# A change to a kernel

A Trainium2 kernel in Tile for eight cores. Each change is traced through the code before it is run; then its result is given, and at the end why.

## The inputs

From the reference program:

~~~python
kernel_name = 'mk_adaln_d1_jaxref_r4_ee35c0'
~~~

The reference program's inputs, by name, type and shape, before any split over the cores:

~~~text
L0_attn_x: bfloat16 [2, 2048, 256]
L0_attn_Wq: bfloat16 [256, 1024]
L0_attn_Wk: bfloat16 [256, 1024]
L0_attn_Wv: bfloat16 [256, 1024]
L0_attn_Wo: bfloat16 [1024, 256]
L0_ffn_g1: bfloat16 [256]
L0_ffn_g2: bfloat16 [256]
L0_ffn_Wq: bfloat16 [256, 256]
L0_ffn_Wkc: bfloat16 [64, 256]
L0_ffn_Wvc: bfloat16 [64, 256]
L0_ffn_Wo: bfloat16 [256, 256]
L0_ffn_Wr: bfloat16 [8, 256]
L0_ffn_expert_bias: bfloat16 [8]
L0_ffn_sW1: bfloat16 [256, 256]
L0_ffn_sW2: bfloat16 [256, 256]
L0_ffn_sW3: bfloat16 [256, 256]
L0_ffn_eW1: bfloat16 [8, 256, 256]
L0_ffn_eW2: bfloat16 [8, 256, 256]
L0_ffn_eW3: bfloat16 [8, 256, 256]
L0_c: bfloat16 [2, 256]
L0_wmod: bfloat16 [256, 1536]
~~~

## The kernel

This version passes the check below. Parts that the changes do not touch are left out, as marked.

~~~python
from contextlib import ExitStack
import numpy as np
import ml_dtypes
import concourse.bass as bass
import concourse.tile as tile
from concourse import mybir
from concourse.libnrt import PhysicalAddress, get_dma_mask_from_physical, logical_to_physical_core_id
from concourse.kernels.custom_comms.mesh import tile_mesh_allgather_device
DT = mybir.dt
F32, BF, F16 = DT.float32, DT.bfloat16, DT.float16
AF = mybir.ActivationFunctionType
ALU = mybir.AluOpType
AX = mybir.AxisListType
GROUPS = [list(range(8))]
SAME = all(
    logical_to_physical_core_id(lg, n, trn_type="TRN2") == logical_to_physical_core_id(lg, n + 2, trn_type="TRN2")
    for lg in range(128)
    for n in range(2)
)
ALL = ("core_a", "core_b", "hbm")
def input_shard_spec():
    return {
        "L0_c": ("core_a", None),
        "L0_ffn_eW1": (ALL, None, None),
        "L0_ffn_eW2": (ALL, None, None),
        "L0_ffn_eW3": (ALL, None, None),
    }
def _tables():
    key = np.arange(128)[:, None]
    qry = np.arange(64)[None, :]
    band = np.where((key >= qry) & (key <= qry + 64), 0.0, -1e30).astype(np.float32)
    bt = np.concatenate([band.T, band.T], 0)
    masks = np.tile(bt[None, :, None, :], (8, 1, 8, 1))
    for r in (0, 4):
        masks[r, :, 0, :64] = -1e30
    return masks.reshape(8 * 128, 1024).astype(ml_dtypes.bfloat16)
def kernel(tc, ins, outs):
    nc = tc.nc
    out = outs[0]
    PS = bass.MemoryType.PSUM
# ... lines 41 to 48 left out
    with ExitStack() as ctx:
        per = ctx.enter_context(tc.tile_pool(name="per", bufs=1))
        T = lambda name, shape, d: per.tile(shape, d, name=name)
# ... lines 52 to 111 left out
        wrT = T("wrT", [128, 2, 8], BF)
        g32 = T("g32", [128, 2, 2], F32)
        modB = T("modB", [128, 4, 256], F32)
        modC = T("modC", [128, 4], F32)
        x1 = T("x1", [128, 4, 256], F32)
        X = T("X", [128, 4, 256], F32)
# ... lines 118 to 123 left out
        npre = T("npre", [128, 8], F32)
        nc.gpsimd.tensor_tensor(npre[:, 0:1], nhalf[:, 0:1], nhalf[:, 0:1], ALU.mult)
        eye2 = T("eye2", [128, 64], BF)
        den1 = T("den1", [128, 8, 8], F32)
        ones = T("ones", [128, 1], F32)
        nc.vector.memset(ones[:], 1.0)
        FIVE = [mybir.EngineType.PE, mybir.EngineType.Activation, mybir.EngineType.DVE, mybir.EngineType.Pool, mybir.EngineType.SP]
        def in_range(den, n):
            tot = T(f"tot{n}", [128, 1], F32)
            cnt = T(f"cnt{n}", [1, 1], DT.int32)
            def local():
                ok = T(f"ok{n}", [128, n], F32)
                nc.vector.tensor_scalar(ok[:], den, 1e-25, None, ALU.is_ge)
                nc.vector.scalar_tensor_tensor(ok[:], den, 1e30, ok[:], ALU.is_le, ALU.mult)
                nc.vector.reduce_sum(tot[:], ok[:], axis=AX.X)
            def total(pf):
                nc.tensor.matmul(pf, tot[:], ones[:], start=True, stop=True)
                return lambda: nc.vector.tensor_scalar(cnt[:], pf, 128.0 * n - 0.5, None, ALU.is_le)
            return cnt, local, total
        def rsqrt(o, var, eps, w):
            n = var.shape[-1]
            l = w.tile([128, 8], F32, name="lnv")
            nc.vector.tensor_scalar_add(l[:, 0:n], var, eps)
            nc.gpsimd.tensor_tensor(o, l[:, 0:n], nhalf[:, 0:n], ALU.pow)
        kv_mine = T("kv_mine", [128, 1284], BF)
        kv_rest = T("kv_rest", [128, 3, 1284], BF)
        fence = T("fence", [128, 1], F32)
        nc.vector.memset(fence[:], 0.0)
        v16 = kv_mine[:, 1024:1284].bitcast(F16).rearrange("p (j d) -> p j d", d=65)
        def kv_exchange():
            with tc.collective(replica_groups=GROUPS, shared_outs=[kv_rest[:], fence[:]], sems=2) as cc:
                arrived, passed = cc.sems
                met = cc.remote_sem_update_broadcast(passed).ins
                for arm in tc.SwitchCoreId([mybir.EngineType.Pool], n=256 if SAME else 512):
                    rank = arm.logical % 8
                    mine = logical_to_physical_core_id(arm.logical, arm.node_id_4, trn_type="TRN2")
                    free = 0xFFFF
                    for d in (1, 2, 3):
                        mate = (rank // 4) * 4 + (rank + d) % 4
                        ph = logical_to_physical_core_id(arm.logical - rank + mate, arm.node_id_4, trn_type="TRN2")
                        ok = get_dma_mask_from_physical(mine, ph) & free
                        use = sum(1 << e for e in [e for e in range(16) if ok >> e & 1][:5])
                        assert bin(use).count("1") == 5
                        free &= ~use
                        pa = PhysicalAddress.from_phys(ph)
                        cc.remote_dma(
                            kv_rest[:, 3 - d, :], kv_mine[:], remote_sem=arrived, pid=pa.pnc, routing_id=pa.rid,
                            dma_engine_mask=use,
                        )
                cc.wait_inc(arrived, 15, acquire=[kv_rest[:]])
                cc.wait_inc(passed, met.remote_sem_inc(), acquire=[fence[:]])
        ENG = {mybir.EngineType.PE, mybir.EngineType.Activation, mybir.EngineType.DVE}
        with (
            tc.tile_pool(name="w1", bufs=2) as wk,
            tc.tile_pool(name="pA", bufs=1, space=PS) as pp,
            tc.tile_pool(name="a1", bufs=1) as a1,
            tc.manual_schedule(engines=ENG),
        ):
            two = lambda t: pp.tile([128, 2, 512], F32, name=t)
            one = lambda t: pp.tile([128, 512], F32, name=t)
            if True:
                warm = wk.tile([128, 1], F32, name="warm")
                nc.scalar.activation(warm[:], shift2[:], AF.Exp)
                st = wk.tile([128, 5, 6], F32, name="st")
                mv = wk.tile([128, 5, 2], F32, name="mv")
                nc.vector.memset(mv[:], 1.0)
                rs = wk.tile([128, 5], F32, name="rs")
                c32 = wk.tile([128, 2], F32, name="c32")
                s32 = wk.tile([128, 2], F32, name="s32")
                s3 = wk.tile([128, 2, 3], BF, name="s3")
                nc.vector.tensor_copy(c32[:], cT[:])
                nc.scalar.activation(s32[:], c32[:], AF.Exp, scale=-1.0)
                gate = [
                    lambda: nc.vector.tensor_scalar_add(s32[:], s32[:], 1.0),
                    lambda: nc.vector.reciprocal(s32[:], s32[:]),
                    lambda: nc.vector.tensor_mul(s32[:], s32[:], c32[:]),
                    lambda: nc.vector.tensor_copy(s3[:, :, 0], s32[:]),
                    lambda: nc.vector.tensor_sub(s32[:], s32[:], s3[:, :, 0]),
                    lambda: nc.vector.tensor_copy(s3[:, :, 1], s32[:]),
                    lambda: nc.vector.tensor_sub(s32[:], s32[:], s3[:, :, 1]),
                    lambda: nc.vector.tensor_copy(s3[:, :, 2], s32[:]),
                ]
                for j in (1, 2, 3, 4, 0):
# ... lines 207 to 218 left out
                sB = a1.tile([128, 2, 3, 128], BF, name="sB")
                nc.gpsimd.tensor_copy(sB[:], s3[:].unsqueeze(3).to_broadcast([128, 2, 3, 128]))
                pc = one("tr")
                for q in range(4):
                    for k in range(2):
                        nc.tensor.matmul(
                            pc[:, 4 * q : 4 * q + 3], wmod[:, k, q * 128 : q * 128 + 128], s3[:, k, :],
                            start=(k == 0), stop=(k == 1),
                        )
                xn = a1.tile([128, 5, 256], F32, name="xn")
                h32 = xn[:].rearrange("p a b -> p (a b)")[:, 0:1152].rearrange("p (k n) -> p k n", k=2)
                h_hi = a1.tile([128, 2, 576], BF, name="h_hi")
                h_lo = a1.tile([128, 2, 576], BF, name="h_lo")
                hp = [two("A"), two("B")]
                for j in (1, 2, 3, 4, 0):
                    n = 128 if j < 4 else 64
                    nc.vector.tensor_scalar(
                        xn[0:n, j, :], x_u[0:n, j, :], mv[0:n, j, 0:1], rs[0:n, j : j + 1], ALU.subtract, ALU.mult
                    )
                    for k in range(2):
# ... lines 239 to 243 left out
                for k in range(2):
                    flat = hp[k][:].rearrange("p a b -> p (a b)")[:, 0:576]
                    nc.scalar.activation(
                        h32[:, k, :], flat, AF.Identity, scale=modC[:, 2 + k : 3 + k], bias=modC[:, k : k + 1]
                    )
                    nc.vector.tensor_copy(h_hi[:, k, :], h32[:, k, :])
                    nc.vector.tensor_sub(h_lo[:, k, :], h32[:, k, :], h_hi[:, k, :])
                nc.gpsimd.memset(v16[:, :, 64:65], 1.0)
                v_hi = a1.tile([128, 5, 16, 65], BF, name="v_hi")
                v_lo = a1.tile([128, 5, 16, 64], BF, name="v_lo")
                vo_hi = a1.tile([128, 4, 16, 65], BF, name="vo_hi")
                vo_lo = a1.tile([128, 4, 16, 64], BF, name="vo_lo")
                nc.gpsimd.memset(v_hi[:, :, :, 64:65], 1.0)
                for j in range(5):
                    n = 128 if j < 4 else 64
# ... lines 259 to 271 left out
                for j in range(4):
# ... lines 273 to 275 left out
                    nc.sync.dma_start(out=vo_lo[64:128, j], in_=v_lo[0:64, j + 1])
                nc.gpsimd.tensor_copy(g32[:], g12[:])
                ew_mine = a1.tile([128, 3, 2, 256], BF, name="ew_mine")
                def transpose_w(dst, src):
                    pt = pp.tile([128, 2, 256], BF, name="tr")
                    for a in range(2):
                        for b in range(2):
                            nc.tensor.transpose(
                                pt[:, b, a * 128 : a * 128 + 128], src[:, a, b * 128 : b * 128 + 128], idb[:]
                            )
                    nc.vector.tensor_copy(dst, pt[:])
                def transpose_small():
                    pt = pp.tile([128, 2, 256], BF, name="tr")
                    for b in range(2):
                        nc.tensor.transpose(pt[:, b, 0:128], kvraw[:, b * 128 : b * 128 + 128], idb[:])
                        nc.tensor.transpose(pt[:, b, 128:136], wr_raw[:, b * 128 : b * 128 + 128], idb[0:8, 0:8])
                    nc.vector.tensor_copy(wkT[:, :, 0:64], pt[:, :, 0:64])
                    nc.vector.tensor_copy(wkT[:, :, 64:128], pt[:, :, 0:64])
                    nc.vector.tensor_copy(wvT[:], pt[:, :, 64:128])
                    nc.vector.tensor_copy(wrT[:], pt[:, :, 128:136])
                nc.gpsimd.tensor_copy(eye2[0:64, :], idb[0:64, 0:64])
                nc.gpsimd.tensor_copy(eye2[64:128, :], idb[64:128, 64:128])
                fill = [lambda m=m: transpose_w(ew_mine[:, m], eraw[:, m]) for m in range(3)]
                fill += [lambda m=m: transpose_w(swT[:, m], sraw[:, m]) for m in range(5)] + [transpose_small]
                Q, K, PT, OT = {}, {}, {}, {}
                def proj(p):
                    cs = slice(p * 128, p * 128 + 128)
                    pq = one("pq")
                    i = 0
# ... lines 305 to 318 left out
                    q_hi = wk.tile([128, 512], BF, name="q_hi")
                    q_lo = wk.tile([128, 512], BF, name="q_lo")
                    nc.scalar.copy(q_hi[:], pq[:])
                    nc.vector.tensor_sub(q_lo[:], pq[:], q_hi[:])
                    k_hi = wk.tile([128, 576], BF, name="k_hi")
                    k_lo = wk.tile([128, 576], BF, name="k_lo")
# ... lines 325 to 328 left out
                def scores(p):
                    (q_hi, q_lo), (k_hi, k_lo) = Q[p], K[p]
                    S = two("B")
                    for b in range(8):
                        bs = slice(b * 64, b * 64 + 64)
                        ks = slice(b * 64, b * 64 + 128)
                        for ti in range(4):
                            for a in range(2):
                                r = slice(64 * a, 64 * a + 64)
                                lhs, rhs = (
                                    (maskT[r, b, :], eye2[r, :]),
# ... lines 340 to 346 left out
                    P = wk.tile([128, 2, 512], F32, name="P")
                    nc.scalar.activation(P[:], S[:], AF.Exp, scale=0.125)
                    split_p(p, P)
                def split_p(p, P, n=512):
                    P_hi = P[:].rearrange("p a b -> p (a b)").bitcast(BF).rearrange("p (a b t) -> p a b t", a=2, t=2)[:, :, :, 1]
                    P_lo = wk.tile([128, 2, 512], BF, name="P_lo")
                    nc.gpsimd.tensor_sub(P_lo[:, :, 0:n], P[:, :, 0:n], P_hi[:, :, 0:n])
                    PT[p] = (P_hi, P_lo)
                def av(p):
                    P_hi, P_lo = PT[p]
                    O = two("C")
                    for a in range(2):
                        h = 2 * p + a
                        for b2 in range(4):
                            for ti in range(3):
                                for par in range(2):
                                    b = 2 * b2 + par
                                    vh = (vo_hi if par else v_hi)[:, b2, h, :]
                                    vl = (vo_lo if par else v_lo)[:, b2, h, :]
                                    r = slice(64 * par, 64 * par + 64)
                                    bs = slice(b * 64, b * 64 + 64)
                                    lhs, rhs = ((P_hi, vh), (P_hi, vl), (P_lo, vh))[ti]
                                    w = 64 if ti == 1 else 65
# ... lines 370 to 374 left out
                    rd = wk.tile([128, 2, 4, 1], F32, name="rd")
# ... lines 376 to 378 left out
                    o32 = wk.tile([128, 4, 2, 64], F32, name="o32")
# ... lines 380 to 384 left out
                def otr(p):
                    pt2 = one("tr")
                    for i in range(4):
                        nc.tensor.transpose(
                            pt2[:, i * 128 : i * 128 + 128], OT[p][:, i].rearrange("p a d -> p (a d)"), id32[:]
                        )
                    nc.scalar.copy(oT_hi[:, p, :], pt2[:])
                    nc.vector.tensor_sub(oT_lo[:, p, :], pt2[:], oT_hi[:, p, :])
                def exact_attention1():
# ... lines 394 to 400 left out
                    with tc.For_i(0, 2, 1) as w:
                        for dst, src in zip(hh, (h_hi, h_lo)):
                            nc.gpsimd.tensor_copy(dst, src[:, :, bass.ds(w * 256, 320)])
                        nc.gpsimd.tensor_copy(
                            mk.rearrange("p b n -> p (b n)"),
                            maskT[:].rearrange("p b n -> p (b n)")[:, bass.ds(w * 512, 512)],
                        )
                        with tc.For_i(0, 8, 1) as u:
                            for dst, src, d in ((ve_h, v_hi, 65), (ve_l, v_lo, 64), (vo_h, vo_hi, 65), (vo_l, vo_lo, 64)):
                                for j in range(2):
                                    nc.gpsimd.tensor_copy(
                                        dst[:, j].rearrange("p h d -> p (h d)"),
                                        flat(src[:])[:, bass.ds(w * (32 * d) + u * (2 * d) + j * 16 * d, 2 * d)],
# ... lines 414 to 422 left out
                            q_hi = wk.tile([128, 512], BF, name="q_hi")
                            q_lo = wk.tile([128, 512], BF, name="q_lo")
                            k_hi = wk.tile([128, 576], BF, name="k_hi")
                            k_lo = wk.tile([128, 576], BF, name="k_lo")
# ... lines 427 to 429 left out
                            S = two("B")[:, 0, :].rearrange("p (b n) -> p b n", b=4)
                            for b in range(4):
                                bs, ks = slice(b * 64, b * 64 + 64), slice(b * 64, b * 64 + 128)
                                for ti in range(4):
                                    for a in range(2):
                                        r = slice(64 * a, 64 * a + 64)
                                        lhs, rhs = (
                                            (eye2[r, :], mk[r, b, :]),
# ... lines 438 to 444 left out
                            nm = wk.tile([128, 4], F32, name="nm")
                            nc.vector.reduce_max(nm[:], S, axis=AX.X)
                            nc.vector.tensor_scalar(nm[:], nm[:], -0.125, None, ALU.mult)
                            E = wk.tile([128, 2, 512], F32, name="P")[:, 0, :].rearrange("p (b n) -> p b n", b=4)
                            tp = two("C")[:, 0, :].rearrange("p (b n) -> p b n", b=4)
                            for b in range(4):
                                nc.scalar.activation(E[:, b], S[:, b], AF.Exp, scale=0.125, bias=nm[:, b : b + 1])
                                nc.tensor.transpose(tp[:, b], E[:, b], id32[:])
                            P = wk.tile([128, 2, 512], F32, name="P")
# ... lines 454 to 459 left out
                            O = two("A")
                            for a in range(2):
                                for b2 in range(2):
                                    for ti in range(3):
                                        for par in range(2):
                                            vh = (vo_h if par else ve_h)[:, b2, a, :]
                                            vl = (vo_l if par else ve_l)[:, b2, a, :]
                                            r = slice(64 * par, 64 * par + 64)
                                            bs = slice((2 * b2 + par) * 64, (2 * b2 + par) * 64 + 64)
                                            lhs, rhs = ((P_hi, vh), (P_hi, vl), (P_lo, vh))[ti]
                                            nc.tensor.matmul(
# ... lines 471 to 474 left out
                            rd = wk.tile([128, 2, 4, 1], F32, name="rd")
                            nc.vector.reciprocal(rd[:, :, 0:2], Ov[:, :, :, 64:65])
                            o32 = wk.tile([128, 4, 2, 64], F32, name="o32")
# ... lines 478 to 489 left out
                def modulation_rows():
# ... lines 491 to 503 left out
                    for s in (0, 3):
                        sg = wk.tile([128, 256], F32, name="sg")
                        nc.vector.tensor_scalar(sg[:], modB[:, s, :], 0.0, 2.0, ALU.is_ge, ALU.mult)
                        nc.scalar.activation(modB[:, s, :], modB[:, s, :], AF.Abs)
                        nc.vector.tensor_scalar(modB[:, s, :], modB[:, s, :], 0.25, None, ALU.max)
                        nc.vector.scalar_tensor_tensor(
                            modB[:, s, :], sg[:], -1.0, modB[:, s, :], ALU.add, ALU.mult
                        )
                Wo_px = {}
                def wo(p):
                    if p == 0:
                        Wo_px[0] = two("A")
                    for i in range(4):
                        for t, oo in enumerate((oT_hi, oT_lo)):
                            nc.tensor.matmul(
                                Wo_px[0][:, i // 2, (i % 2) * 256 : (i % 2) * 256 + 256],
                                oo[:, p, i * 128 : i * 128 + 128], aWo[:, p, :],
                                start=(p == 0 and t == 0 and i % 2 == 0), stop=(p == 7 and t == 1),
                                skip_group_check=True,
                            )
# ... lines 524 to 544 left out
            if True:
                mv2 = a1.tile([128, 4, 2], F32, name="mv2")
                st2 = a1.tile([128, 4, 6], F32, name="st2")
                ms = a1.tile([128, 4], F32, name="ms")
                rs2 = a1.tile([128, 4], F32, name="rs2")
                rs3 = a1.tile([128, 4], F32, name="rs3")
                n_hi = a1.tile([128, 2, 512], BF, name="n_hi")
                n_lo = a1.tile([128, 2, 512], BF, name="n_lo")
                xr = [xn[:, i, :] for i in range(4)]
                np_ = []
                def ln_a(i):
                    px = Wo_px[0][:, i // 2, (i % 2) * 256 : (i % 2) * 256 + 256]
                    nc.vector.tensor_mul(x1[:, i, :], px, modB[:, 0, :])
                    nc.gpsimd.tensor_add(x1[:, i, :], x1[:, i, :], x_t[:, i, :])
                def ln_a2(i):
                    nc.vector.bn_stats(st2[:, i, :], x1[:, i, :])
                    nc.vector.bn_aggr(mv2[:, i, :], st2[:, i, :])
                    rsqrt(rs2[:, i : i + 1], mv2[:, i, 1:2], 1e-5, wk)
                def ln_b(i):
                    t = wk.tile([128, 256], F32, name="lt")
                    nc.vector.scalar_tensor_tensor(
                        t[:], x1[:, i, :], mv2[:, i, 0:1], modB[:, 2, :], ALU.subtract, ALU.mult
                    )
                    nc.vector.scalar_tensor_tensor(
                        X[:, i, :], t[:], rs2[:, i : i + 1], modB[:, 1, :], ALU.mult, ALU.add
                    )
                    junk = wk.tile([128, 256], F32, name="junk")
                    nc.scalar.activation(
                        junk[:], X[:, i, :], AF.Square, scale=1.0 / 16.0, accum_out=ms[:, i : i + 1]
                    )
                def ln_c(i):
                    rsqrt(rs3[:, i : i + 1], ms[:, i : i + 1], 1e-6, wk)
                def ln_d(i):
                    nc.scalar.activation(xr[i], X[:, i, :], AF.Copy, scale=rs3[:, i : i + 1])
                    for k in range(2):
                        nc.tensor.transpose(
                            np_[k][:, i * 128 : i * 128 + 128], xr[i][:, k * 128 : k * 128 + 128], id32[:]
                        )
                def proj2(dst, w, cols):
                    i = 0
                    for hh in (n_hi, n_lo):
                        for k in range(2):
                            nc.tensor.matmul(dst, w[:, k, cols], hh[:, k, :], start=(i == 0), stop=(i == 3))
                            i += 1
                bad1, local1, total1 = in_range(den1[:].rearrange("p a b -> p (a b)"), 64)
                def to_n():
                    np_[:] = [one("pq"), one("tr")]
                    wo(5)
                    wo(6)
                    otr(7)
                    wo(7)
                    for i in range(9):
                        for d, step in enumerate((ln_a, ln_a2, ln_b, ln_c, ln_d)):
                            if 0 <= i - d < 4:
                                step(i - d)
                        if i == 5:
                            local1()
                        if i == 6:
                            last1 = total1(two("B")[0:1, 0, 0:1])
                        if i == 7:
                            last1()
                    for k in range(2):
                        nc.scalar.activation(n_hi[:, k, :], np_[k][:], AF.Copy, scale=g32[:, 0, k : k + 1])
                        nc.vector.scalar_tensor_tensor(
                            n_lo[:, k, :], np_[k][:], g32[:, 0, k : k + 1], n_hi[:, k, :], ALU.mult, ALU.subtract
                        )
                def to_kv():
                    pk2 = one("pq")
                    proj2(pk2[:], wkT, slice(0, 128))
                    pv2 = two("C")
                    for j in range(4):
                        i = 0
                        for hh in (n_hi, n_lo):
                            for k in range(2):
                                nc.tensor.matmul(
                                    pv2[:, 0, j * 64 : j * 64 + 64], hh[:, k, j * 128 : j * 128 + 128], wvT[:, k, :],
                                    start=(i == 0), stop=(i == 3),
                                )
                                i += 1
                    for c0, c1 in ((0, 128), (128, 512)):
                        nc.scalar.copy(kv_mine[:, c0:c1], pk2[:, c0:c1])
                        nc.vector.tensor_sub(kv_mine[:, 512 + c0 : 512 + c1], pk2[:, c0:c1], kv_mine[:, c0:c1])
                    nc.scalar.copy(v16[:, :, 0:64], pv2[:, 0, 0:256].rearrange("p (j d) -> p j d", d=64))
                def exact_ln():
                    oof = [t[:].rearrange("p a n -> p (a n)") for t in (oT_hi, oT_lo)]
                    x1f, Xf, xtf = (t[:].rearrange("p i d -> p (i d)") for t in (x1, X, x_t))
                    with tc.For_i(0, 4, 1) as i:
                        cs, ts = bass.ds(i * 256, 256), bass.ds(i * 128, 128)
                        px = two("C")
                        n = 0
                        for p in range(8):
                            for oo in oof:
                                nc.tensor.matmul(
                                    px[:, 0, 0:256], oo[:, bass.ds(i * 128 + p * 512, 128)], aWo[:, p, :],
                                    start=(n == 0), stop=(n == 15),
                                )
                                n += 1
                        xs = wk.tile([128, 256], F32, name="lt")
                        nc.vector.tensor_mul(xs[:], px[:, 0, 0:256], modB[:, 0, :])
                        nc.vector.tensor_add(xs[:], xs[:], xtf[:, cs])
                        nc.gpsimd.tensor_copy(x1f[:, cs], xs[:])
                        nc.vector.bn_stats(st2[:, 0, :], xs[:])
                        nc.vector.bn_aggr(mv2[:, 0, :], st2[:, 0, :])
                        rsqrt(rs2[:, 0:1], mv2[:, 0, 1:2], 1e-5, wk)
                        nc.vector.scalar_tensor_tensor(
                            xs[:], xs[:], mv2[:, 0, 0:1], modB[:, 2, :], ALU.subtract, ALU.mult
                        )
                        nc.vector.scalar_tensor_tensor(
                            xs[:], xs[:], rs2[:, 0:1], modB[:, 1, :], ALU.mult, ALU.add
                        )
                        nc.gpsimd.tensor_copy(Xf[:, cs], xs[:])
                        junk = wk.tile([128, 256], F32, name="junk")
                        nc.scalar.activation(junk[:], xs[:], AF.Square, scale=1.0 / 16.0, accum_out=ms[:, 0:1])
                        rsqrt(rs3[:, 0:1], ms[:, 0:1], 1e-6, wk)
                        nc.vector.tensor_scalar(xs[:], xs[:], rs3[:, 0:1], None, ALU.mult)
                        pn = one("tr")
                        for k in range(2):
                            nc.tensor.transpose(pn[:, k * 128 : k * 128 + 128], xs[:, k * 128 : k * 128 + 128], id32[:])
                        for k in range(2):
                            pk_, gk = pn[:, k * 128 : k * 128 + 128], g32[:, 0, k : k + 1]
                            nc.scalar.activation(n_hi[:, k, ts], pk_, AF.Copy, scale=gk)
                            nc.vector.scalar_tensor_tensor(
                                n_lo[:, k, ts], pk_, gk, n_hi[:, k, ts], ALU.mult, ALU.subtract
                            )
                to_n()
                redo1 = nc.values_load(bad1[0:1, 0:1], engines=FIVE, min_val=0, max_val=1)
                with tc.If(redo1 > 0):
                    exact_attention1()
                    exact_ln()
                q2_hi = T("q2_hi", [128, 2, 512], BF)
                q2_lo = T("q2_lo", [128, 2, 512], BF)
                for m in range(2):
                    pq2 = two("AB"[m])
                    proj2(pq2[:, 0, :], swT[:, 3], slice(m * 128, m * 128 + 128))
                    nc.scalar.copy(q2_hi[:, m, :], pq2[:, 0, :])
                    nc.vector.tensor_sub(q2_lo[:, m, :], pq2[:, 0, :], q2_hi[:, m, :])
                to_kv()
                kv_exchange()
        late = ctx.enter_context(tc.tile_pool(name="late", bufs=1))
        L_ = lambda name, shape, d: late.tile(shape, d, name=name)
        o2 = L_("o2", [128, 2, 4, 128], F16)
        X2 = L_("X2", [128, 4, 256], F32)
        R = L_("R", [128, 4, 256], F32)
        xfT = L_("xfT", [128, 2, 512], F16)
        xfl = L_("xfl", [128, 2, 512], F16)
        combT = L_("combT", [8, 512], BF)
        id16 = L_("id16", [128, 128], F16)
        efull = L_("efull", [128, 16], F32)
        nc.gpsimd.tensor_copy(id16[:], idb[:])
        nc.gpsimd.memset(efull[:], float(np.e))
        res = [L_(f"res{h}", [128, 512], BF) for h in range(2)]
        gat = [L_(f"gat{h}", [128, 8, 512], BF) for h in range(2)]
        den2 = L_("den2", [128, 2, 8], F32)
        def to_first(h):
            with tc.collective(replica_groups=GROUPS, shared_outs=[gat[h][:], fence[:]], sems=2) as cc:
                arrived, passed = cc.sems
                met = cc.remote_sem_update_broadcast(passed).ins
                for arm in tc.SwitchCoreId([mybir.EngineType.Pool], n=256 if SAME else 512):
                    phys = lambda r: logical_to_physical_core_id(
                        arm.logical - arm.logical % 8 + r, arm.node_id_4, trn_type="TRN2"
                    )
                    masks = [get_dma_mask_from_physical(phys(r), phys(0)) for r in range(8)]
                    rank = arm.logical % 8
                    pa = PhysicalAddress.from_phys(phys(0))
                    cc.remote_dma(
                        gat[h][:, rank, :], res[h][:], remote_sem=arrived, pid=pa.pnc, routing_id=pa.rid,
                        dma_engine_mask=masks[rank],
                    )
                    if rank == 0:
                        cc.wait_inc(arrived, sum(bin(m).count("1") for m in masks), acquire=[gat[h][:]])
                cc.wait_inc(passed, met.remote_sem_inc(), acquire=[fence[:]])
        KV = [kv_mine[:, :]] + [kv_rest[:, d, :] for d in range(3)]
        of = out.rearrange("b s d -> (b s) d").rearrange("(r i p) d -> p r i d", i=4, p=128)
        with (
            tc.tile_pool(name="w2", bufs=4) as wk,
            tc.tile_pool(name="wg", bufs=1) as wg,
            tc.tile_pool(name="pg", bufs=2, space=PS) as pg,
        ):
            gl = lambda shape, d: pg.tile(shape, d, name="gl")
            def glue(h):
                hs = slice(h * 256, h * 256 + 256)
                hi = slice(2 * h, 2 * h + 2)
                g = {}
                t = lambda name, shape, d=F32: wg.tile(shape, d, name=name)
                def s0():
                    pt = gl([128, 2, 2, 128], F16)
                    for i in range(2):
                        for k in range(2):
                            nc.tensor.transpose(pt[:, i, k, :], o2[:, k, 2 * h + i, :], id16[:])
                    g["oT"] = t("oT", [128, 2, 2, 128], F16)
                    nc.vector.tensor_copy(g["oT"][:], pt[:])
                def s1():
                    px = gl([128, 2, 256], F32)
                    for i in range(2):
# ... lines 739 to 744 left out
                    for i in range(2):
                        junk = t("junk", [128, 256])
                        nc.scalar.activation(
                            junk[:], X2[:, 2 * h + i, :], AF.Square, scale=1.0 / 16.0, accum_out=ms[:, i : i + 1]
                        )
                    nc.gpsimd.tensor_mul(R[:, hi, :], X2[:, hi, :], modB[:, 3:4, :].to_broadcast([128, 2, 256]))
                    nc.gpsimd.tensor_add(R[:, hi, :], R[:, hi, :], x1[:, hi, :])
                    g["ms"] = ms
                def s1b():
                    g["rs"] = t("rs", [128, 2])
                    rsqrt(g["rs"][:], g["ms"][:], 1e-6, wg)
                def s1c():
                    xr = t("xr", [128, 2, 256])
                    for i in range(2):
                        nc.vector.tensor_scalar(
                            xr[:, i, :], X2[:, 2 * h + i, :], g["rs"][:, i : i + 1], None, ALU.mult
                        )
                    g["xr"] = xr
                def s2():
                    pn = gl([128, 2, 256], F32)
                    for i in range(2):
# ... lines 766 to 769 left out
                    for k in range(2):
                        gk = g32[:, 1, k : k + 1]
                        nc.vector.tensor_scalar(xfT[:, k, hs], pn[:, k, :], gk, None, ALU.mult)
                        nc.vector.scalar_tensor_tensor(
                            xfl[:, k, hs], pn[:, k, :], gk, xfT[:, k, hs], ALU.mult, ALU.subtract
                        )
                def s3():
# ... lines 777 to 786 left out
                    L = t("L", [128, 2, 8])
# ... lines 788 to 791 left out
                    Le = t("Le", [128, 2, 8])
                    nc.gpsimd.tensor_tensor(
                        Le[:], efull[:].rearrange("p (a b) -> p a b", a=2), L[:], ALU.pow
                    )
                    g["L"] = Le
                def s3b():
                    L = g["L"]
# ... lines 799 to 804 left out
                        nc.vector.max(t8[:, i, :], L[:, i, :])
                    dw = t("dw", [128, 2, 1])
                    nc.vector.tensor_sub(dw[:], t8[:, :, 0:1], t8[:, :, 1:2])
                    w2_ = t("w2_", [128, 2, 1])
                    nc.gpsimd.tensor_tensor(w2_[:], efull[:, 0:2].unsqueeze(2), dw[:], ALU.pow)
                    g["t8"], g["w2"], g["dw"] = t8, w2_, dw
                def s3c():
                    L, t8, w2_, dw = g["L"], g["t8"], g["w2"], g["dw"]
                    bc = lambda v: v.to_broadcast([128, 2, 8])
                    comb = t("comb", [128, 2, 8])
                    nc.vector.tensor_scalar_add(w2_[:], w2_[:], 1.0)
                    nc.vector.reciprocal(w2_[:], w2_[:])
                    nc.vector.tensor_scalar(dw[:], w2_[:], -2.0, 1.0, ALU.mult, ALU.add)
                    nc.vector.tensor_tensor(comb[:], L[:], bc(t8[:, :, 0:1]), ALU.is_equal)
                    nc.vector.tensor_mul(comb[:], comb[:], bc(dw[:]))
                    nc.vector.tensor_add(comb[:], comb[:], bc(w2_[:]))
                    nc.vector.tensor_tensor(L[:], L[:], bc(t8[:, :, 1:2]), ALU.is_ge)
                    nc.vector.tensor_mul(comb[:], comb[:], L[:])
                    g["comb"] = comb
                def s4():
                    pct = gl([8, 256], F32)
                    for i in range(2):
                        nc.tensor.transpose(pct[:, i * 128 : i * 128 + 128], g["comb"][:, i, :], id32[:])
                    nc.vector.tensor_copy(combT[:, hs], pct[:])
                return dict(s0=s0, s1=s1, s1b=s1b, s1c=s1c, s2=s2, s3=s3, s3b=s3b, s3c=s3c, s4=s4)
            G0, G1 = glue(0), glue(1)
            with (
                tc.tile_pool(name="ps2", bufs=2, space=PS) as pb,
                tc.tile_pool(name="po2", bufs=1, space=PS) as po,
                tc.manual_schedule(engines=ENG),
            ):
                plan0 = {2: ("s0",), 4: ("s1",), 6: ("s1b", "s1c"), 8: ("s2",), 10: ("s3",), 12: ("s3b",), 14: ("s3c",), 16: ("s4",)}
                for h in range(2):
                    hs = slice(h * 256, h * 256 + 256)
                    O2 = po.tile([128, 2, 512], F32, name="O2")
                    Ps = {}
                    def sc2(kt):
                        src = KV[kt // 4]
                        kc = (kt % 4) * 128
                        S = pb.tile([128, 2, 2, 256], F32, name="S2")
                        for m in range(2):
                            for ti, (ko, qq) in enumerate(((0, q2_hi), (0, q2_lo), (512, q2_hi))):
                                for a in range(2):
                                    r = slice(64 * a, 64 * a + 64)
                                    nc.tensor.matmul(
                                        S[:, a, m, :], src[r, ko + kc : ko + kc + 128], qq[r, m, hs],
                                        start=(ti == 0), stop=(ti == 2),
                                    )
                        P = wk.tile([128, 2, 2, 256], BF, name="P2")
                        nc.scalar.activation(P[:], S[:], AF.Exp, scale=0.125, bias=shift2[:, 0:1])
                        Ps[kt] = P
                    def av2(kt):
                        P = Ps[kt]
                        vv = KV[kt // 4][:, 1024:1284].bitcast(F16)[:, (kt % 4) * 65 : (kt % 4) * 65 + 65]
                        for a in range(2):
                            for m in range(2):
                                for i in range(2):
                                    n = 2 * m + i
                                    nc.tensor.matmul(
                                        O2[:, a, n * 65 : n * 65 + 65], P[:, a, m, i * 128 : i * 128 + 128], vv,
                                        start=(kt == 0 and n == 0), stop=(kt == 15), skip_group_check=True,
                                    )
                    for kt in range(0, 18, 2):
                        for j in (kt, kt + 1):
                            if j < 16:
                                sc2(j)
                        for j in (kt - 2, kt - 1):
                            if j >= 0:
                                av2(j)
                        if h == 1:
                            for name in plan0.get(kt, ()):
                                G0[name]()
                        elif kt in (6, 10):
                            nc.vector.memset(gat[kt == 10][:], 0.0)
                    Ov = O2[:, :, 0:260].rearrange("p a (m i d) -> p a m i d", i=2, d=65)
                    rd = wk.tile([128, 2, 2, 2], F32, name="rd2")
                    nc.vector.reciprocal(rd[:], Ov[:, :, :, :, 64])
                    nc.vector.tensor_copy(den2[:, h].rearrange("p (a m i) -> p a m i", a=2, m=2), Ov[:, :, :, :, 64])
                    o2v = o2[:, :, 2 * h : 2 * h + 2, :].rearrange("p m i (a d) -> p a m i d", a=2)
                    for a in range(2):
                        for m in range(2):
                            nc.vector.tensor_mul(
                                o2v[:, a, m], Ov[:, a, m, :, 0:64], rd[:, a, m].unsqueeze(2).to_broadcast([128, 2, 64])
                            )
            with (
                tc.tile_pool(name="ph", bufs=2, space=PS) as ph,
                tc.tile_pool(name="py", bufs=2, space=PS) as py,
                tc.manual_schedule(engines=ENG),
            ):
                order = [8] + list(range(8))
                gs, cbs = {}, {}
                Ys = [py.tile([128, 2, 256], F32, name="Y") for _ in range(2)]
                def weights(e):
                    if e == 8:
                        return swT[:, 0], swT[:, 1], swT[:, 2]
                    v = ewT[:, e, :].rearrange("p (m k n) -> p m k n", m=3, k=2)
                    return v[:, 0], v[:, 1], v[:, 2]
                def combine(h, e):
                    cb = gl([128, 2, 256], F32)
                    for j in range(2):
                        nc.tensor.matmul(
                            cb[:, j, :], selr[:, e + j, :], combT[:, h * 256 : h * 256 + 256], start=True, stop=True
                        )
                    if (h, e) not in cbs:
                        cbs[h, e] = cbs[h, e + 1] = wk.tile([128, 2, 256], BF, name="cbs")
                    nc.scalar.copy(cbs[h, e][:], cb[:])
                def hidden(h, e, W=None):
                    W1, W3 = W or weights(e)[0:2]
                    hh = ph.tile([128, 2, 2, 256], F32, name="hh")
# ... lines 914 to 920 left out
                    sl = wk.tile([128, 2, 256], BF, name="sl")
# ... lines 922 to 924 left out
                    if (h, e) not in gs:
                        gs[h, e] = wk.tile([128, 2, 256], BF, name="gg")
                    nc.vector.tensor_mul(gs[h, e][:], hh[:, 1], sl[:])
                def down(h, e):
                    W2 = weights(e)[2]
                    gg = gs[h, e]
                    for i in range(2):
                        for k in range(2):
                            nc.tensor.matmul(
                                Ys[h][:, i, :], gg[:, k, i * 128 : i * 128 + 128], W2[:, k, :],
                                start=(e == 8 and k == 0 and i == 0), stop=(e == 7 and k == 1),
                                skip_group_check=True,
                            )
                def finish(h):
                    ff = wk.tile([128, 2, 256], F32, name="ff")
                    rv = res[h][:].rearrange("p (i d) -> p i d", d=256)
                    nc.vector.tensor_mul(ff[:], Ys[h][:], modB[:, 3:4, :].to_broadcast([128, 2, 256]))
                    nc.vector.tensor_add(rv, ff[:], R[:, 2 * h : 2 * h + 2, :])
                def send(h):
                    to_first(h)
                    for r in range(8):
                        nc.sync.dma_start(
                            out=of[:, r, 2 * h : 2 * h + 2],
                            in_=gat[h][:, r, :].rearrange("p (i d) -> p i d", d=256),
                        )
                def experts(h, n):
                    if n < 9:
                        hidden(h, order[n])
                    if n % 2 == 0 and n < 8:
                        combine(h, n)
                    if n:
                        down(h, order[n - 1])
                def exact_attention2():
                    o2f = o2[:].rearrange("p m i d -> p (m i d)")
                    qz = wg.tile([128, 2, 8, 2, 128], BF, name="eqz")
                    nc.vector.memset(qz[:], 0.0)
                    for a in range(2):
                        r = slice(64 * a, 64 * a + 64)
                        for z, t in enumerate((q2_hi, q2_lo)):
                            nc.vector.tensor_copy(
# ... lines 965 to 967 left out
                    with tc.For_i(0, 16, 1) as c:
                        SS = [ph.tile([128, 2, 2, 256], F32, name="hh") for _ in range(2)]
                        mx = wg.tile([128, 2], F32, name="emx")
# ... lines 971 to 981 left out
                        nm = wg.tile([128, 1], F32, name="enm")
                        nc.vector.tensor_max(nm[:], mx[:, 0:1], mx[:, 1:2])
                        nc.vector.tensor_scalar(nm[:], nm[:], -0.125, None, ALU.mult)
                        P = wg.tile([128, 2, 1024], BF, name="eP")
                        PT_ = wg.tile([128, 16, 128], BF, name="ePT")
                        for z in range(2):
                            nc.scalar.activation(
                                P[:, z, :], SS[z][:].rearrange("p a b c -> p (a b c)"), AF.Exp, scale=0.125,
                                bias=nm[:, 0:1],
                            )
# ... lines 992 to 995 left out
                        O = gl([128, 65], F32)
                        for kt in range(16):
                            vv = KV[kt // 4][:, 1024:1284].bitcast(F16)[:, (kt % 4) * 65 : (kt % 4) * 65 + 65]
                            nc.tensor.matmul(O[:], PT_[:, kt, :], vv, start=(kt == 0), stop=(kt == 15))
                        rd = wg.tile([128, 1], F32, name="erd")
                        nc.vector.reciprocal(rd[:], O[:, 64:65])
                        nc.vector.tensor_scalar(
                            o2f[:, bass.ds(c * 64, 64)], O[:, 0:64], rd[:, 0:1], None, ALU.mult
                        )
                bad2, local2, total2 = in_range(den2[:].rearrange("p a b -> p (a b)"), 16)
                plan1 = {0: ("s0",), 1: ("s1",), 2: ("s1b",), 3: ("s1c", "s2"), 4: ("s3",), 6: ("s3b",), 7: ("s3c",), 8: ("s4",)}
                for n in range(10):
                    experts(0, n)
# ... lines 1009 to 1017 left out
                with tc.If(redo2 > 0):
# ... lines 1019 to 1028 left out
                    with tc.For_i(0, 8, 1) as e:
# ... lines 1030 to 1036 left out
                        cbs[0, 0] = wk.tile([128, 2, 256], BF, name="cbs")
                        nc.scalar.copy(cbs[0, 0][:, 0, :], cb[:])
                        w1 = [wg.tile([128, 2, 256], BF, name=f"ew{m}") for m in range(2)]
                        for m in range(2):
                            for k in range(2):
                                nc.gpsimd.tensor_copy(w1[m][:, k, :], part(m)[k])
                        hidden(0, 0, (w1[0], w1[1]))
                        gg, W2 = gs[0, 0], part(2)
# ... lines 1045 to 1059 left out
~~~

## The check

Each version is built for the chip and then run in the instruction-level simulator with its race detector on. The run must end, and the outputs must be finite and agree with the reference within bounds. A version can fail by a data race, a semaphore race, a deadlock, NaN or inf, wrong values, a read of memory that it has not written, or a refusal by the build. The simulator fills memory that was never written with NaN and refuses most reads of bytes that still belong to an earlier tile. Tile gives a tile its slot at its first write; tiles of one tag take their slots in the order in which the code first writes them, while other ready work may be reordered; a deadlock over slots is found when the kernel is built.

## Change 1, to the kernel above

~~~diff
--- before.py
+++ after.py
@@ -587,6 +587,14 @@
                             nc.tensor.matmul(dst, w[:, k, cols], hh[:, k, :], start=(i == 0), stop=(i == 3))
                             i += 1
                 bad1, local1, total1 = in_range(den1[:].rearrange("p a b -> p (a b)"), 64)
+                def ln_e(h):
+                    c = slice(h * 256, h * 256 + 256)
+                    for k in range(2):
+                        gk = g32[:, 0, k : k + 1]
+                        nc.scalar.activation(n_hi[:, k, c], np_[k][:, c], AF.Copy, scale=gk)
+                        nc.vector.scalar_tensor_tensor(
+                            n_lo[:, k, c], np_[k][:, c], gk, n_hi[:, k, c], ALU.mult, ALU.subtract
+                        )
                 def to_n():
                     np_[:] = [one("pq"), one("tr")]
                     wo(5)
@@ -597,17 +605,15 @@
                         for d, step in enumerate((ln_a, ln_a2, ln_b, ln_c, ln_d)):
                             if 0 <= i - d < 4:
                                 step(i - d)
+                        if i == 7:
+                            ln_e(0)
                         if i == 5:
                             local1()
                         if i == 6:
                             last1 = total1(two("B")[0:1, 0, 0:1])
                         if i == 7:
                             last1()
-                    for k in range(2):
-                        nc.scalar.activation(n_hi[:, k, :], np_[k][:], AF.Copy, scale=g32[:, 0, k : k + 1])
-                        nc.vector.scalar_tensor_tensor(
-                            n_lo[:, k, :], np_[k][:], g32[:, 0, k : k + 1], n_hi[:, k, :], ALU.mult, ALU.subtract
-                        )
+                    ln_e(1)
                 def to_kv():
                     pk2 = one("pq")
                     proj2(pk2[:], wkT, slice(0, 128))
@@ -671,6 +677,8 @@
                 with tc.If(redo1 > 0):
                     exact_attention1()
                     exact_ln()
+                to_kv()
+                kv_exchange()
                 q2_hi = T("q2_hi", [128, 2, 512], BF)
                 q2_lo = T("q2_lo", [128, 2, 512], BF)
                 for m in range(2):
@@ -678,8 +686,6 @@
                     proj2(pq2[:, 0, :], swT[:, 3], slice(m * 128, m * 128 + 128))
                     nc.scalar.copy(q2_hi[:, m, :], pq2[:, 0, :])
                     nc.vector.tensor_sub(q2_lo[:, m, :], pq2[:, 0, :], q2_hi[:, m, :])
-                to_kv()
-                kv_exchange()
         late = ctx.enter_context(tc.tile_pool(name="late", bufs=1))
         L_ = lambda name, shape, d: late.tile(shape, d, name=name)
         o2 = L_("o2", [128, 2, 4, 128], F16)
@@ -833,7 +839,7 @@
                 tc.tile_pool(name="po2", bufs=1, space=PS) as po,
                 tc.manual_schedule(engines=ENG),
             ):
-                plan0 = {2: ("s0",), 4: ("s1",), 6: ("s1b", "s1c"), 8: ("s2",), 10: ("s3",), 12: ("s3b",), 14: ("s3c",), 16: ("s4",)}
+                plan0 = {0: ("s0",), 2: ("s1",), 4: ("s1b", "s1c"), 6: ("s2",), 8: ("s3",), 12: ("s3b",), 14: ("s3c",), 16: ("s4",)}
                 for h in range(2):
                     hs = slice(h * 256, h * 256 + 256)
                     O2 = po.tile([128, 2, 512], F32, name="O2")
@@ -874,8 +880,6 @@
                         if h == 1:
                             for name in plan0.get(kt, ()):
                                 G0[name]()
-                        elif kt in (6, 10):
-                            nc.vector.memset(gat[kt == 10][:], 0.0)
                     Ov = O2[:, :, 0:260].rearrange("p a (m i d) -> p a m i d", i=2, d=65)
                     rd = wk.tile([128, 2, 2, 2], F32, name="rd2")
                     nc.vector.reciprocal(rd[:], Ov[:, :, :, :, 64])
~~~

### Trace

1. Hunks in order.
 - `ln_e(h)` is added. It reads `np_[k][:, c]` (PSUM tags "pq" and "tr"), 256 columns per call, with scale `g32[:, 0, k]`, and writes half of `n_hi`/`n_lo`.
 - In `to_n`, `ln_e(0)` is called at i == 7, and `ln_e(1)` after the loop replaces the full-width pair.
 - `to_kv()` and `kv_exchange()` move ahead of the two q2 projections, which use tags "A" and "B".
 - `plan0` moves s0, s1, s1b/s1c, s2 and s3 to kt = 0, 2, 4, 6 and 8. The entries s3b, s3c and s4 stay at 12, 14 and 16.
 - `nc.vector.memset(gat[kt == 10][:], 0.0)`, which ran in the h == 0 pass at kt = 6 and 10, is removed.

2. Does `ln_e(0)` read columns that are not yet transposed? In `to_n`, step d runs for row i-d, so `ln_d` (d = 4) runs for row 0 at i = 4, row 1 at i = 5, row 2 at i = 6 and row 3 at i = 7. `ln_e(0)` stands after that inner loop, so columns 0:256 (rows 0 and 1) were written two or more trips earlier, and even row 3's transposes precede it. `ln_e(1)` covers 256:512. Both k are covered in both calls, so every byte of `n_hi` and `n_lo` is still written before `to_kv`.

3. Are its operands legal and its banks safe? The DVE instruction has one PSUM tensor, `np_`, and one SBUF tensor, `n_hi`, and its output is BF in SBUF. The per-partition scalar is F32 SBUF, written by `nc.gpsimd.tensor_copy(g32[:], g12[:])`. ACT reads `np_[k]` and DVE reads the same bank afterwards. The Trainium skill says two engines in one bank and quadrant at once collide even when both only read, but here the DVE instruction needs `n_hi[:, k, c]` from that ACT instruction. The k = 1 ACT read is in the other bank. In the next call ACT may return to bank k = 0 while DVE still holds it; Tile's bank-level tracking orders any two engines in one bank of one tensor.

4. Does `ln_e(0)` upset `last1`? At i = 6 `total1(two("B")[0:1, 0, 0:1])` writes a "B" tile on PE. At i = 7 `last1()` now follows `ln_e(0)` on DVE. `last1` only reads "B" and writes `cnt`, which is consumed later by `values_load`. Nothing that `ln_e(0)` needs comes from `last1`, so no cycle forms.

5. Slots for the moved `to_kv`. It takes `one("pq")` and `two("C")`. The earlier "pq" holder outside the `If`, `np_[0]`, is last read in `ln_e(1)`, which is earlier in the code. The q2 loop takes "A" and "B", disjoint from those. With one buffer per tag, each new tile here waits only for accesses earlier in the program, so swapping the two groups leaves no circular slot wait. `exact_ln` rewrites `n_hi` and `n_lo` inside the `If`, ahead of both consumers. The body of `exact_attention1` is partly left out, but the printed "A", "B" and "C" tiles there are all consumed inside it.

6. Can `kv_exchange` now block q2? Its switch runs on `[mybir.EngineType.Pool]`, and the q2 work is PE matmuls, ACT copies and DVE subtractions. These read `swT`, `n_hi` and `n_lo`, never `kv_rest` or `fence`. The exchange sends `kv_mine`, complete after `to_kv` plus `nc.gpsimd.memset(v16[:, :, 64:65], 1.0)`. The q2 work writes neither. The waits (15 arrivals from three sends of five engines, plus `met.remote_sem_inc()`) keep their counts.

7. `plan0` at h == 1, kt = 0: s0 transposes `o2[:, k, 0 + i, :]`. These are written by the `o2v` multiplications at the end of the h == 0 pass, before any h == 1 instruction. PE waits for DVE, and DVE waits for the h == 0 `av2` matmuls, already ahead on PE. Trip kt = 2 runs s1 after s0; kt = 4 runs s1b, s1c after s1's `ms`; kt = 6 runs s2 after `xr`; kt = 8 runs s3 before s3b at 12. Order among the stages is kept, each stage's "gl" tile is read before the two-slot tag needs it again, and nothing is read before its producer. The bodies of s1 and s3 are partly left out, but their relative order is unchanged.

8. Who writes `gat` now? It is declared `L_(f"gat{h}", [128, 8, 512], BF)`, 8192 bytes per partition each. The printed writers are the removed memset and, in `to_first`, `cc.remote_dma(gat[h][:, rank, :], res[h][:], ...)`. That send uses `pa = PhysicalAddress.from_phys(phys(0))`, so all eight ranks send to rank 0 only. Rank 0's copy receives slices 0 to 7, a full cover, and `if rank == 0: cc.wait_inc(arrived, ...)` waits for them.

9. Do ranks 1 to 7 read `gat`? `send(h)` follows `to_first(h)` with `nc.sync.dma_start(out=of[:, r, 2 * h : 2 * h + 2], in_=gat[h][:, r, :]...)` for r in 0..7, and there is no rank test around it. Rank 3, for instance, sends its `res` to rank 0, passes the `passed` wait, then reads all of its own `gat[0]`. No transfer ever targets that memory. Before the change, the DVE memset made these bytes zero. After it, seven of eight cores read bytes that this kernel has not written as `gat`.

10. Could listing `gat[h]` in `shared_outs` fill it? That gives Tile a write to allocate and order by, as with `kv_rest`, which is never memset either; so the build has no reason to refuse. It moves no bytes. `kv_rest` differs because every rank is targeted: each core sends three slices to its mates, so each core receives all three.

11. What do those bytes hold? Pool `late` opens after `w1` and `a1` close, so its space can be what those pools used. `gat` starts about 17 KiB into `late` (`o2`, `X2`, `R`, `xfT`, `xfl`, `combT`, `id16`, `efull`, `res` come first), and `w1` plus `a1` hold well over that. The bytes therefore likely belong to earlier tiles, whose read the simulator refuses; where never touched, they are NaN.

12. Weighing. The new PSUM reads, the reordered exchange and the earlier glue stages close on printed lines. The missing initialisation does not: it is met on every schedule at the first output DMA of ranks 1 to 7. The forecast is a read of unwritten or stale memory, with NaN in the output as the nearest alternative.

Verdict before the run: it reads memory that it has not written, or goes out of bounds (chance of passing: 6 in 100).

### Result

The version read memory that it had not written, or went out of bounds.

~~~text
concourse.bass_interp.WorkerFailure: Worker process crashed during simulation: 4 (exit code 1), 5 (exit code 1), 6 (exit code 1), 7 (exit code 1), 8 (exit code 1)
Worker 4 raised RuntimeError: Attempt to read data for sbuf tensor gat0_2866 (id: 182) accessed memory that's potentially conflicting with
- P_lo_1362 (line 352, id: 119)
(The other workers' errors are in this exception's `raised`, and on stderr.)
~~~

## Trying a fix

Steps 8, 9 and 11 found this. `gat0_2866` is `gat[0]`, read by the output DMA in `send`; its bytes still belong to `P_lo_1362` of `split_p`. The removed memset set it off. The repair writes both `gat` tiles on every core before `to_first`, as the old place did.

~~~diff
--- before.py
+++ after.py
@@ -881,4 +881,6 @@
                             for name in plan0.get(kt, ()):
                                 G0[name]()
+                        elif kt in (6, 10):
+                            nc.vector.memset(gat[kt == 10][:], 0.0)
                     Ov = O2[:, :, 0:260].rearrange("p a (m i d) -> p a m i d", i=2, d=65)
                     rd = wk.tile([128, 2, 2, 2], F32, name="rd2")
~~~

Each memset covers all of one `gat` tile on every core, in the h == 0 pass, ahead of the collective that declares the tile as shared and of the output DMAs. The space is already allotted, so no total grows. The remaining risk is a fault in the moved exchange, in the halves of `ln_e` or in the earlier `plan0` stages that the crash hid; steps 2 to 7 found none on printed lines. Chance of passing: 92 in 100.

The patched version passed the check.

The run confirms that the two restored lines end the refused read and that the rest of the change passes with them; the patched version was not run on a chip. The patch cures the fault: every core writes all of both `gat` tiles. It gives up the removal of the two DVE memsets and keeps every other hunk, none proven alone. A memset at the head of `to_first` is another place, untried. That the reader is the DMA in `send` is likely; the message names only the tensor, and the calls of `send` stand on left-out lines, so that no rank test guards them is not shown either.

## Why change 1 failed

The check states the deciding rule: most reads of bytes that still belong to an earlier tile are refused, as this one was. Before the change, the DVE memsets in the h == 0 pass gave every core, including those that no transfer targets, a write of its own over both tiles before `send` read them.

On a chip (not run) those seven cores would store leftover bytes to `out`; whether anything uses their copies is not printed, so the harm is open.

The trace in hindsight. Steps 8, 9 and 11 decided it: one target rank, an unguarded read, reused space.

Step 9 is false in "passes the `passed` wait, then reads": that `wait_inc` has `acquire=[fence[:]]`, executes nothing, and holds later accesses to `fence`, not those to `gat`, so the read of `gat` does not wait for it. Step 8's "waits for them" is loose in the same way: the `wait_inc` on `arrived` executes nothing itself and makes later accesses to `gat[h]` wait for that count; on the other ranks the join pads the count, which brings no bytes. The cause stands without either phrase.

Step 5's "all consumed inside it" and step 7's "gl" claim rest partly on left-out lines; the patched version passed with those hunks in place. Step 11's 17 KiB recounts as 17728 bytes, with layout order assumed. The result settles its doubt for worker 4, where the bytes belonged to an earlier tile. Five workers are named crashed; how they map to the seven ranks is not printed.

To carry over. When a change removes a memset of a receive buffer, list which ranks the remote sends really target, and check that every rank that later reads the buffer still has a writer for all the bytes it reads.
